# A change to a kernel

A Trainium2 kernel in Tile for eight cores. Each change is traced through the code before it is run; then its result is given, and at the end why.

## The inputs

From the reference program:

~~~python
kernel_name = 'mk_hybrid_d1_jaxref_r4_b17724'
~~~

The reference program's inputs, by name, type and shape, before any split over the cores:

~~~text
L0_attn_a_x: bfloat16 [4, 2048, 256]
L0_attn_a_Wq: bfloat16 [256, 256]
L0_attn_a_Wk: bfloat16 [256, 256]
L0_attn_a_Wv: bfloat16 [256, 256]
L0_attn_a_Wo: bfloat16 [256, 256]
L0_attn_b_Wq: bfloat16 [256, 256]
L0_attn_b_bq: bfloat16 [256]
L0_attn_b_Wk: bfloat16 [256, 256]
L0_attn_b_bk: bfloat16 [256]
L0_attn_b_Wv: bfloat16 [256, 256]
L0_attn_b_bv: bfloat16 [256]
L0_ffn_W_r: bfloat16 [256, 256]
L0_ffn_W_k: bfloat16 [256, 256]
L0_ffn_W_v: bfloat16 [256, 256]
L0_ffn_mu_r: bfloat16 [256]
L0_ffn_mu_k: bfloat16 [256]
~~~

## The kernel

This version passes the check below.

~~~python
import numpy as np
from contextlib import ExitStack
import concourse.bass as bass
import concourse.tile as tile
from concourse import mybir
from concourse.libnrt import CoreAddress
from concourse.replica_groups import get_dma_mask_from_physical, logical_to_physical_core_id
AF = mybir.ActivationFunctionType
ALU = mybir.AluOpType
AX = mybir.AxisListType
f32 = mybir.dt.float32
i32 = mybir.dt.int32
bf = mybir.dt.bfloat16
POOL = mybir.EngineType.Pool
D = 256
T = 2048
NB = 16
EPS = 1e-5
NEG = -30000.0
WARM = 384
def input_shard_spec():
    ab = ("core_a", "core_b")
    return {
        "L0_attn_a_x": (ab, None, None),
        "L0_attn_a_Wq": ("hbm", None),
        "L0_attn_a_Wk": ("hbm", None),
        "L0_attn_a_Wv": ("hbm", None),
        "L0_attn_a_Wo": (None, "hbm"),
    }
def _bf16(a):
    import ml_dtypes
    return np.asarray(a, dtype=ml_dtypes.bfloat16)
def _tables():
    pos = np.arange(T)
    rows = np.stack([np.ones(T), (pos // 8) * 8, pos % 8]).astype(np.float32)
    sel = np.zeros((8, 3, 2, 256), np.float32)
    for r in range(8):
        g = r & 1
        for i in range(8):
            slope = np.float64(2.0) ** (-8.0 * (8 * g + i + 1) / 16)
            slope = np.float64(np.float32(slope))
            parts = []
            rem = slope
            for _ in range(3):
                p = np.float64(_bf16(rem))
                parts.append(p)
                rem = rem - p
            c0 = (i // 4) * 128 + (i % 4) * 32
            for k, p in enumerate(parts):
                sel[r, 0, 0, c0 + 16 + 2 * k] = p
                sel[r, 0, 0, c0 + 17 + 2 * k] = p
                sel[r, 1, 0, c0 + 22 + 2 * k] = -1
                sel[r, 2, 0, c0 + 23 + 2 * k] = -1
                sel[r, 1, 1, c0 + 16 + 2 * k] = 1
                sel[r, 2, 1, c0 + 17 + 2 * k] = 1
                sel[r, 0, 1, c0 + 22 + 2 * k] = p
                sel[r, 0, 1, c0 + 23 + 2 * k] = p
            sel[r, 0, 1, c0 + 28] = 1
    csel = np.zeros((128, 3, 128), np.float32)
    csum = np.zeros((128, 32), np.float32)
    for j in range(4):
        for e, (c1, c2, c3) in enumerate([(-0.5, -2, 0), (-0.5, 0, 0), (-0.5, 2, 0), (0, 0, 0.125)]):
            csel[32 * j : 32 * j + 16, :, 32 * j + 28 + e] = [c1, c2, c3]
        csum[32 * j : 32 * j + 16, j] = 1
    p = np.arange(128)[:, None]
    j = np.arange(128)[None]
    diag = np.where(p > j, NEG, 0.0)
    jj = np.arange(256)[None]
    maskq = np.where((jj >= p) & (jj <= p + 128), 0.0, NEG)
    cc = np.concatenate([np.arange(64), np.arange(128, 192)])[None]
    keep = (cc >= p % 64) & (cc <= p % 64 + 128)
    tabs = np.concatenate([np.eye(128), diag, diag.T, csel.reshape(128, 384), np.where(keep, 0.0, NEG), keep, maskq, csum], axis=1)
    return rows, sel, tabs
def kernel(tc, ins, outs):
    nc = tc.nc
    with ExitStack() as es:
        const = es.enter_context(tc.sbuf_pool(name="const", bufs=1))
        _build(tc, nc, ins, outs[0], es, const)
def _build(tc, nc, ins, out, es, const):
    rows, sel, tabs = _tables()
    pid = nc.sync.partition_id()
    wk = es.enter_context(tc.sbuf_pool(name="wk", bufs=2))
    pp = es.enter_context(tc.sbuf_pool(name="pp", bufs=4))
    ps_s = es.enter_context(tc.psum_pool(name="ps_s", bufs=3))
    ps_m = es.enter_context(tc.psum_pool(name="ps_m", bufs=1))
    def mm(o, l, r, start=True, stop=True, **kw):
        return nc.tensor.matmul(o, l, r, start=start, stop=stop, skip_group_check=True, **kw)
    def ctile(shape, dt, name, tag=None):
        return const.tile(shape, dt, name=name, tag=tag or name)
    def chain(a, b):
        tc.add_manual_dep(a.ins, b.ins.name, mybir.DependencyInfo(
            mybir.DependencyClass.NoSync, mybir.DependencyReason.SCHED_ONLY), reason="concurrent row or column tiles")
    alt = [0, 0]
    fast = [0]
    keep_warm = [1]
    def misc(shape, dt, name):
        alt[1] += 1
        if alt[0] and alt[1] % 2:
            n = int(np.prod(shape[1:])) * (2 if dt == bf else 4)
            assert n <= 2048
            t = ps_s.tile([128, 4096 // (2 if dt == bf else 4)], dt, name=name + "s", tag="s")
            v = t[0 : shape[0], 0 : n // (2 if dt == bf else 4)]
            if len(shape) == 3:
                v = v.rearrange("p (a b) -> p a b", a=shape[1])
            elif len(shape) == 4:
                v = v.rearrange("p (a b c) -> p a b c", a=shape[1], b=shape[2])
            return v
        return ps_m.tile(shape, dt, name=name, tag="misc")
    V, S, G = nc.vector, nc.scalar, nc.gpsimd
    pend = []
    nxt = []
    def s_tile():
        return ps_s.tile([128, 2, 512], f32, name="s")
    def step(emit_s, emit_pv):
        first = nxt.pop() if nxt else s_tile()
        pend.append((emit_pv, emit_s(first, s_tile())))
        if len(pend) > 1:
            return drain(1)
    def run(steps):
        last = None
        for st in steps:
            last = step(*st) or last
        return last
    def heat(v):
        for j in range(4):
            mm(v[32 * j : 32 * j + 32, :], ident[:, 0:32], wsrc[:, 0 : v.shape[-1]], tile_position=(0, 32 * j))
    def warm():
        t = s_tile()
        heat(t[:, 0, 0:WARM])
        nxt.append(t)
    def drain(n=None):
        last = None
        for _ in range(len(pend) if n is None else n):
            f, st = pend.pop(0)
            last = f(st)
        return last
    x_in = ins["L0_attn_a_x"]
    xr = x_in[0].rearrange("(n p) d -> p n d", p=128)
    x_tm = ctile([128, NB, D], bf, "x_tm", "tA")
    wnat = ctile([128, 3, D], bf, "wnat")
    tabt = ctile([128, tabs.shape[1]], bf, "tabt")
    tabh = nc.inline_tensor(np.ascontiguousarray(_bf16(tabs)), name="tb_tabs")
    prow = ctile([3, T], bf, "prow", "tP")
    prh = nc.inline_tensor(_bf16(rows), name="tb_prow")
    selh = nc.inline_tensor(_bf16(sel.reshape(24, 512)), name="tb_sel")
    selt = ctile([3, 2, 256], bf, "selt")
    nc.sync.dma_start(out=x_tm[:, 0:2, :], in_=xr[:, 0:2, :])
    nc.scalar.dma_start(out=x_tm[:, 2:4, :], in_=xr[:, 2:4, :])
    nc.sync.dma_start(out=tabt[:], in_=tabh[:, :])
    for i, nm in enumerate(["Wq", "Wk", "Wv"]):
        [nc.sync, nc.scalar, nc.sync][i].dma_start(out=wnat[:, i, :], in_=ins["L0_attn_a_" + nm][:, :])
    nc.scalar.dma_start(out=prow[:], in_=prh[:, :])
    nc.sync.dma_start(out=selt[:].rearrange("a b c -> a (b c)"), in_=selh[bass.ds(pid * 3, 3), :])
    for i in range(1, 4):
        nc.scalar.dma_start(out=x_tm[:, 4 * i : 4 * i + 4, :], in_=xr[:, 4 * i : 4 * i + 4, :])
    ident = tabt[:, 0:128]
    mneg = tabt[:, 128:256]
    mnegT = tabt[:, 256:384]
    cselt = [tabt[:, 384 + 128 * i : 512 + 128 * i] for i in range(3)]
    maskt = tabt[:, 768:896].rearrange("p (c e) -> p c e", e=64)
    keept = tabt[:, 896:1024].rearrange("p (c e) -> p c e", e=64)
    maskq = tabt[:, 1024:1280]
    csum = tabt[:, 1280:1312]
    wsrc = ctile([128, 512], bf, "wsrc")
    V.memset(wsrc[:], 0.0)
    def rsqrt(var, n, y, tag):
        v = wk.tile([128, 8], f32, name="ve" + tag)
        u = wk.tile([128, 8], f32, name="u" + tag)
        h = wk.tile([128, 8], i32, name="h" + tag)
        v, u, h = v[:, 0:n], u[:, 0:n], h[:, 0:n]
        V.tensor_scalar(v, var, EPS, None, ALU.add)
        V.tensor_scalar(h, v.bitcast(i32), 1, None, ALU.arith_shift_right)
        V.tensor_scalar(y.bitcast(i32), h, -1.0, float(0x5F3759DF), ALU.mult, ALU.add)
        for _ in range(2):
            V.tensor_tensor(u, v, y, ALU.mult)
            V.scalar_tensor_tensor(u, u, -0.5, y, ALU.mult, ALU.mult)
            V.scalar_tensor_tensor(y, u, 1.5, y, ALU.add, ALU.mult)
    def stats(src, mv, tag):
        st = wk.tile([128, 6], f32, name="st" + tag, bufs=4)
        V.bn_stats(st[:], src)
        V.bn_aggr(mv, st[:])
    def ln_blocks(src, n, dst, tag):
        mv = wk.tile([128, 8, 2], f32, name="mv" + tag)
        rs = wk.tile([128, 8], f32, name="rs" + tag)
        for i in range(n):
            stats(src(i), mv[:, i, :], tag)
        rsqrt(mv[:, 0:n, 1], n, rs[:, 0:n], tag)
        for i in range(n):
            V.tensor_scalar(dst(i), src(i), mv[:, i, 0:1], rs[:, i : i + 1], ALU.subtract, ALU.mult)
    wTp = ctile([128, 2, 2, 256], bf, "wTp")
    wvT = ctile([128, 2, 128], bf, "wvT")
    V.memset(wTp[:], 0.0)
    for c in range(2):
        pt = misc([128, 3, 128], bf, "ptw")
        for i in range(3):
            nc.tensor.transpose(pt[:, i, :], wnat[:, i, c * 128 : (c + 1) * 128], ident)
        dq = wTp[:, c, 0, :].rearrange("p (h e) -> p h e", e=32)[:, :, 0:16]
        dk = wTp[:, c, 1, :].rearrange("p (h e) -> p h e", e=32)[:, :, 0:16]
        S.mul(dq, pt[:, 0, :].rearrange("p (h e) -> p h e", e=16), 0.25)
        S.copy(dk, pt[:, 1, :].rearrange("p (h e) -> p h e", e=16))
        S.copy(wvT[:, c, :], pt[:, 2, :])
    wod = ctile([128, 2, 128], bf, "wod")
    woT = ctile([128, D], bf, "woT")
    nc.scalar.dma_start(out=wod[:], in_=ins["L0_attn_a_Wo"][:, :].rearrange("(a p) d -> p a d", p=128))
    xnT = ctile([128, 2, T], bf, "xnT", "tX")
    QTb = ctile([128, 2, T], bf, "QTb", "tQ")
    QTa = ctile([128, 2, T], bf, "QTa", "tU")
    KTa = ctile([128, 2, T], bf, "KTa", "tW")
    Vaug = ctile([128, NB, 8, 32], bf, "Vaug", "tY")
    mpad = ctile([128, 2, 128], bf, "mpad")
    krun = ctile([1, 2, 4], f32, "krun")
    flags = ctile([1, 8], i32, "flags")
    V.memset(krun[:], 0.0)
    yl = [ctile([128, 2, 7, D], bf, "yl0"), ctile([128, 2, 4, D], bf, "yl1")]
    xl = [ctile([128, 7, D], bf, "xl0"), ctile([128, 4, D], bf, "xl1")]
    gath = tc.dram_tile([4, T, D], bf, name="gath")
    G.memset(mpad[:], 0.0)
    G.memset(Vaug[:, :, :, 16:32], 1.0)
    cc = es.enter_context(
        tc.collective(replica_groups=[list(range(8))], shared_outs=[yl[0][:], yl[1][:], gath[:, :, :]], sems=5))
    sem_y = cc.sems[0:2]
    sem_g = cc.sems[2:5]
    def send(arm, target, dst, src, sem):
        base = arm.logical - arm.logical % 8
        ph = logical_to_physical_core_id(base + target)
        pa = CoreAddress.from_physical(ph)
        mask = get_dma_mask_from_physical(arm.pa.phys, ph)
        cc.remote_dma(dst, src, remote_sem=sem, pid=pa.pnc, routing_id=pa.rid, dma_engine_mask=mask)
    def increments(arm, sender, target):
        base = arm.logical - arm.logical % 8
        a = logical_to_physical_core_id(base + sender)
        b = logical_to_physical_core_id(base + target)
        return bin(get_dma_mask_from_physical(a, b)).count("1")
    def max_steps(b, gr, pe_mask):
        w = 128 * (b + 1)
        bs = slice(128 * b, 128 * b + 128)
        col = mpad[:, gr, :].rearrange("p (h e) -> p h e", e=32)[:, :, 28:29]
        for pr in range(2):
            cp = col[:, 2 * pr : 2 * pr + 2, :]
            for k0 in range(0, w, 512):
                kw = min(512, w - k0)
                ts = s_tile()
                for jj in range(2):
                    j = 2 * pr + jj
                    r = slice(32 * j, 32 * j + 32)
                    mm(ts[:, jj, 0:kw], QTb[r, gr, bs], KTa[r, gr, k0 : k0 + kw], tile_position=(32 * j, 0))
                if k0 + kw == w and pe_mask:
                    for jj in range(2):
                        mm(ts[:, jj, kw - 128 : kw], ident, mnegT, start=False)
                elif k0 + kw == w:
                    V.tensor_tensor(ts[:, :, kw - 128 : kw], ts[:, :, kw - 128 : kw],
                                    mnegT.unsqueeze(1).to_broadcast([128, 2, 128]), ALU.add)
                if k0 == 0:
                    V.tensor_reduce(cp, ts[:, :, 0:kw], AX.X, ALU.max, negate=True)
                else:
                    m2 = wk.tile([128, 2, 1], bf, name="m2")
                    V.tensor_reduce(m2[:], ts[:, :, 0:kw], AX.X, ALU.max, negate=True)
                    V.tensor_tensor(cp, cp, m2[:], ALU.min)
            if pr == 0:
                yield
        pc = misc([128, 128], f32, "pcm")
        mm(pc[:], mpad[:, gr, :], ident)
        V.tensor_tensor(QTa[:, gr, bs], pc[:], QTb[:, gr, bs], ALU.add)
        yield
    def true_max(b, gr):
        for _ in max_steps(b, gr, False):
            pass
    def proj(t):
        sl = slice(512 * t, 512 * t + 512)
        xn = wk.tile([128, 4, D], bf, name="xn")
        ln_blocks(lambda i: x_tm[:, 4 * t + i, :], 4, lambda i: xn[:, i, :], "a")
        for c in range(2):
            pt = misc([128, 512], bf, "ptx")
            for i in range(4):
                nc.tensor.transpose(pt[:, i * 128 : (i + 1) * 128], xn[:, i, c * 128 : (c + 1) * 128], ident)
            (S.copy if t < 2 else V.tensor_copy)(xnT[:, c, sl], pt[:])
            yield
        for gr in range(2):
            gs = slice(128 * gr, 128 * gr + 128)
            pq = misc([128, 512], f32, "pq")
            for c in range(2):
                mm(pq[:], wTp[:, c, 0, gs], xnT[:, c, sl], start=c == 0, stop=False)
            mm(pq[:], selt[:, 0, gs], prow[:, sl], start=False)
            S.copy(QTb[:, gr, sl], pq[:])
            yield
            pk = misc([128, 512], f32, "pk")
            for c in range(2):
                mm(pk[:], wTp[:, c, 1, gs], xnT[:, c, sl], start=c == 0, stop=False)
            mm(pk[:], selt[:, 1, gs], prow[:, sl], start=False)
            S.copy(KTa[:, gr, sl], pk[:])
            yield
    def prep_wo():
        for gr in range(2):
            wop = misc([128, D], bf, "wop")
            nc.tensor.transpose(wop[:, 0:128], wod[:, gr, :], ident)
            V.tensor_copy(woT[:, 128 * gr : 128 * gr + 128], wop[:, 0:128])
            yield
    def proj_v(t):
        pv = misc([128, 4, 128], f32, "pv")
        for i in range(4):
            b = 4 * t + i
            for c in range(2):
                mm(pv[:, i, :], xnT[:, c, b * 128 : (b + 1) * 128], wvT[:, c, :], start=c == 0, stop=c == 1)
        S.copy(Vaug[:, 4 * t : 4 * t + 4, :, 0:16], pv[:].rearrange("p b (h e) -> p b h e", e=16))
        yield
    def stat_a(t):
        sl = slice(512 * t, 512 * t + 512)
        mx = wk.tile([128, 2], bf, name="mx")
        for gr in range(2):
            Ps = wk.tile([128, 3, 512], bf, name="P123")
            V.tensor_tensor(Ps[:, 2, :], KTa[:, gr, sl], KTa[:, gr, sl], ALU.mult)
            if t > 0:
                V.tensor_tensor(Ps[:, 1, :], QTb[:, gr, sl], QTb[:, gr, sl], ALU.mult)
                V.tensor_tensor(Ps[:, 0, :], QTb[:, gr, sl], KTa[:, gr, sl], ALU.mult)
            pc = misc([128, 512], f32, "pc")
            lst = [2] if t == 0 else [0, 1, 2]
            for i in lst:
                mm(pc[:], cselt[i], Ps[:, i, :], start=i == lst[0], stop=i == 2)
            if t > 0:
                V.tensor_tensor(QTa[:, gr, sl], pc[:], QTb[:, gr, sl], ALU.add)
            V.tensor_reduce(mx[:, gr : gr + 1], pc[:], AX.X, ALU.max)
            yield
        prw = misc([1, 2, 128], f32, "prw")
        for gr in range(2):
            mm(prw[:, gr, :], mx[:, gr : gr + 1], ident)
        def heads(e):
            return prw[:].rearrange("p g (j e) -> p g j e", e=32)[:, :, :, e]
        V.tensor_tensor(krun[:], krun[:], heads(31), ALU.max)
        if t > 0:
            fa = wk.tile([1, 2, 4], f32, name="fa")
            V.tensor_tensor(fa[:], krun[:], heads(29), ALU.add)
            V.scalar_tensor_tensor(fa[:], fa[:], 68.0 / 74.0, heads(30), ALU.mult, ALU.max)
            fm = wk.tile([1, 1], f32, name="fm")
            V.tensor_reduce(fm[:], fa[:].rearrange("p a b -> p (a b)"), AX.X, ALU.max)
            V.tensor_scalar(flags[:, t - 1 : t], fm[:], 68.0, None, ALU.is_gt)
        yield
    def seq(*gens):
        for g in gens:
            yield from g
    def pull(g, n=1000, until=None):
        for _ in range(n):
            v = next(g, "end")
            if isinstance(v, tuple) or v == "end" or (until and v == until):
                return v
    def drive(steps, g, per=1):
        for st in steps:
            run([st])
            pull(g, per)
    ENG = [mybir.EngineType.PE, mybir.EngineType.DVE]
    def guard_a(t):
        unsafe = nc.values_load(flags[0:1, t - 1 : t], engines=ENG, min_val=0, max_val=1)
        with tc.If(unsafe == 1):
            for gr in range(2):
                for b in range(4 * t, 4 * t + 4):
                    true_max(b, gr)
    atms = {}
    def attn_steps(t):
        atm = wk.tile([128, 4, 128], bf, name="atm")
        atms[t] = atm
        out_ = []
        for gr in range(2):
            accs = []
            for kb in range(4 * t + 4):
                out_.append(a_step(atm, accs, t, gr, kb))
        return out_
    ytms = {}
    def out_proj(t, atm):
        pt = ps_s.tile([128, 8, 128], bf, name="pat", tag="s")
        for b in range(4):
            nc.tensor.transpose(pt[:, b, :], atm[:, b, :], ident)
        aT = wk.tile([128, 4, 128], bf, name="aT")
        V.tensor_copy(aT[:], pt[:, 0:4, :])
        py = ps_s.tile([128, 4, D], f32, name="py", tag="s")
        for b in range(4):
            mm(py[:, b, :], aT[:, b, :], woT[:])
        ytm = wk.tile([128, 4, D], bf, name="ytm")
        ytms[t] = ytm
        V.tensor_copy(ytm[:, 0:2, :], py[:, 0:2, :])
        V.tensor_copy(ytm[:, 2:4, :], py[:, 2:4, :])
    def a_step(atm, accs, qt, gr, kb):
        off = max(0, kb - 4 * qt) * 128
        w = 512 - off
        q0 = qt * 512 + off
        def emit_s(*ts):
            m = None
            for j in (2, 3, 0, 1):
                r = slice(32 * j, 32 * j + 32)
                m0, m = m, mm(ts[j // 2][:, j % 2, 0:w], KTa[r, gr, kb * 128 : (kb + 1) * 128], QTa[r, gr, q0 : q0 + w],
                              tile_position=(32 * j, 0))
                if m0 is not None:
                    chain(m, m0)
            if kb >= 4 * qt:
                for j in range(4):
                    m0, m = m, mm(ts[j // 2][:, j % 2, 0:128], ident, mneg, start=False)
                    chain(m, m0)
            Ps = []
            for pr in range(2):
                P = pp.tile([128, 2, 512], bf, name="P")
                S.activation(P[:, :, 0:w], ts[pr][:, :, 0:w], AF.Exp)
                Ps.append(P)
            return Ps
        def emit_pv(Ps):
            if not accs:
                accs.append(ps_m.tile([128, 512], f32, name="acc", tag="acc"))
            acc = accs[0]
            last = None
            for j in (2, 3, 0, 1):
                m0, last = last, mm(acc[32 * j : 32 * j + 32, off:512], Vaug[:, kb, gr * 4 + j, :], Ps[j // 2][:, j % 2, 0:w],
                          start=kb == 0, stop=kb == 4 * qt + 3, tile_position=(0, 32 * j))
                if m0 is not None:
                    chain(last, m0)
            if kb == 4 * qt + 3:
                with tc.high_priority():
                    ot = wk.tile([128, 512], bf, name="ot")
                    V.tensor_copy(ot[:], acc[:])
                    pt = ps_m.tile([128, 4, 4, 32], bf, name="pto", tag="acc")
                    for b in range(4):
                        nc.tensor.transpose(pt[:, b, :, :], ot[:, b * 128 : (b + 1) * 128], ident)
                    rc = wk.tile([128, 4, 4, 1], f32, name="rc")
                    V.reciprocal(rc[:], pt[:, :, :, 16:17])
                    V.tensor_tensor(
                        atm[:, :, gr * 64 : gr * 64 + 64].rearrange("p b (h e) -> p b h e", e=16),
                        pt[:, :, :, 0:16], rc[:].to_broadcast([128, 4, 4, 16]), ALU.mult)
                    if gr == 1:
                        out_proj(qt, atm)
            elif kb < 4 * qt and keep_warm[0]:
                warm()
            return last
        return emit_s, emit_pv
    def exchange(ts_, wait_seg=None):
        for arm in tc.SwitchCoreId([POOL], n=128):
            r = arm.logical % 8
            g = r & 1
            for t in ts_:
                for tg in range(2):
                    for si, (f, n) in enumerate([(5 * tg, 7), (10 + 2 * tg, 4)]):
                        b0, b1 = max(4 * t, f), min(4 * t + 4, f + n)
                        if b0 < b1:
                            send(arm, r - g + tg, yl[si][:, g, b0 - f : b1 - f, :], ytms[t][:, b0 - 4 * t : b1 - 4 * t, :],
                                 sem_y[0 if t < 3 else 1])
            if wait_seg is not None:
                tot = 0
                for tt in (range(3) if wait_seg == 0 else [3]):
                    for f, n in [(5 * g, 7), (10 + 2 * g, 4)]:
                        if max(4 * tt, f) < min(4 * tt + 4, f + n):
                            tot += increments(arm, r - g, r) + increments(arm, r - g + 1, r)
                cc.wait_inc(sem_y[wait_seg], tot, acquire=[yl[0][:], yl[1][:]] if wait_seg == 0 else [yl[1][:]])
    W = {}
    def prep_weights():
        def load_w(name, eng):
            t = wk.tile([128, 2, D], bf, name="wld", tag="wld", bufs=4)
            eng.dma_start(out=t[:], in_=ins[name][:, :].rearrange("(a p) d -> p a d", p=128))
            return t
        def wT(t, dst_copy):
            for c in range(2):
                pt = misc([128, D], bf, "ptw2")
                for a in range(2):
                    nc.tensor.transpose(pt[:, a * 128 : (a + 1) * 128], t[:, a, c * 128 : (c + 1) * 128], ident)
                dst_copy(c, pt)
                yield
        mu = ctile([128, 2, 2], bf, "mu")
        for i, nm in enumerate(["mu_r", "mu_k"]):
            nc.sync.dma_start(out=mu[:, i, :], in_=ins["L0_ffn_" + nm][:].rearrange("(c p) -> p c", p=128))
        muf = ctile([128, 2, 2, 2], f32, "muf")
        V.tensor_copy(muf[:, :, :, 0], mu[:])
        V.tensor_scalar(muf[:, :, :, 1], mu[:], -1.0, 1.0, ALU.mult, ALU.add)
        for nm, sh in [("wr", [128, 2, 2, D]), ("wk", [128, 2, 2, D]), ("wvf", [128, 2, D]),
                       ("wb", [128, 2, 2, 512]), ("wbv", [128, 2, D]), ("brow", [1, 2, D]), ("bpad", [1, 2, 512]),
                       ("ones", [1, 128]), ("bvb", [128, D])]:
            W[nm] = ctile(sh, bf, "W" + nm)
        W["bcol"] = ctile([128, 2, 4], f32, "Wbcol")
        def scaled(dst, i):
            def f(c, pt):
                for s in range(2):
                    V.tensor_scalar(dst[:, c, s, :], pt[:], muf[:, i, c, s : s + 1], None, ALU.mult)
            return f
        yield from wT(load_w("L0_ffn_W_r", nc.sync), scaled(W["wr"], 0))
        yield from wT(load_w("L0_ffn_W_k", nc.sync), scaled(W["wk"], 1))
        yield from wT(load_w("L0_ffn_W_v", nc.sync), lambda c, pt: V.tensor_scalar(W["wvf"][:, c, :], pt[:], 0.5, None, ALU.mult))
        G.memset(W["wb"][:], 0.0)
        for i, nm in enumerate(["L0_attn_b_Wq", "L0_attn_b_Wk"]):
            t = load_w(nm, nc.sync)
            for c in range(2):
                d = W["wb"][:, i, c, :].rearrange("p (h e) -> p h e", e=32)[:, :, 0:16]
                V.tensor_scalar(d, t[:, c, :].rearrange("p (h e) -> p h e", e=16), 0.25 if i == 0 else 1.0, None, ALU.mult)
        nc.sync.dma_start(out=W["wbv"][:], in_=ins["L0_attn_b_Wv"][:, :].rearrange("(a p) d -> p a d", p=128))
        nc.sync.dma_start(out=W["bvb"][:], in_=ins["L0_attn_b_bv"][:].unsqueeze(0).to_broadcast([128, D]))
        for i, nm in enumerate(["bq", "bk"]):
            nc.sync.dma_start(out=W["brow"][:, i, :], in_=ins["L0_attn_b_" + nm][:].unsqueeze(0))
        bp = W["bpad"]
        G.memset(bp[:], 0.0)
        G.memset(W["ones"][:], 1.0)
        for i in range(2):
            V.tensor_scalar(bp[:, i, :].rearrange("p (h e) -> p h e", e=32)[:, :, 0:16],
                            W["brow"][:, i, :].rearrange("p (h e) -> p h e", e=16), 0.25 if i == 0 else 1.0, None, ALU.mult)
        G.memset(bp[:, 1, :].rearrange("p (h e) -> p h e", e=32)[:, :, 16:17], 1.0)
        pb = misc([128, 8], f32, "pb")
        for i in range(2):
            for hg in range(4):
                mm(pb[:, 4 * i + hg : 4 * i + hg + 1], bp[:, i, hg * 128 : hg * 128 + 128], W["ones"][:, 0:1])
        V.tensor_copy(W["bcol"][:].rearrange("p a b -> p (a b)"), pb[:])
        yield
    def load_xl():
        gs = pid % 2
        xf = x_in[0]
        nc.sync.dma_start(out=xl[0][:], in_=xf[bass.ds(gs * 640, 896), :].rearrange("(n p) d -> p n d", p=128))
        nc.sync.dma_start(out=xl[1][:], in_=xf[bass.ds(gs * 256 + 1280, 512), :].rearrange("(n p) d -> p n d", p=128))
    o_tm = {}
    sqp = ctile([128, 2], bf, "sqp")
    def guard_c(si, c_max):
        pfl = misc([1, 128], f32, "pfl")
        mm(pfl[:], sqp[:, si : si + 1], ident)
        fmc = wk.tile([1, 1], f32, name="fmc")
        V.tensor_reduce(fmc[:], pfl[:], AX.X, ALU.max)
        V.tensor_scalar(flags[:, 4 + si : 5 + si], fmc[:], 60.0 * 60.0, None, ALU.is_gt)
        unsafe = nc.values_load(flags[0:1, 4 + si : 5 + si], engines=ENG, min_val=0, max_val=1)
        with tc.If(unsafe == 1):
            c_max()
    def segment(si, nb, nq, o0, W):
        m = 7 if si == 0 else 4
        sx = str(si)
        x1 = ctile([128, m, D], bf, "x1" + sx, "tA" if si == 0 else "x1" + sx)
        n1 = ctile([128, m, D], bf, "n1" + sx)
        nT = ctile([128, 2, 1 + 128 * m], bf, "nT" + sx)
        kact = ctile([128, 2, 128 * m], bf, "kact" + sx, "tP" if si == 0 else "kact1")
        x2 = ctile([128, m, D], bf, "x2" + sx)
        ob = ctile([128, m, D], bf, "o_tm" + sx)
        o_tm[si] = ob
        if si == 0:
            Qb = ctile([128, 4, 896], bf, "Qb", "tQ")
            Kb = ctile([128, 4, 896], bf, "Kb")
            VL = ctile([128, 7, 16, 32], bf, "VL")
            VU = ctile([128, 7, 16, 32], bf, "VU")
            otb = ctile([128, 4, 768], bf, "otb")
        else:
            halves = []
            for tg in ["tU", "tW", "tY"]:
                t = ctile([128, 4096], bf, "seg1" + tg, tg)
                halves += [t[:, 0:2048], t[:, 2048:4096]]
            Qb, Kb, otb = [h.rearrange("p (a b) -> p a b", a=4) for h in (halves[0], halves[1], halves[5])]
            VL, VU = [h.rearrange("p (a b c) -> p a b c", a=4, b=16) for h in halves[2:4]]
        def pairs(n, f=0):
            return [(b, min(2, n - b)) for b in range(f, n, 2)]
        for ap, val in [(nT[:, :, 0:1], 0.0), (VL[0:64, 0:nb, :, 16:32], 1.0), (VU[64:128, 0:nb, :, 16:32], 1.0),
                        (VL[64:128, 0:nb, :, :], 0.0), (VU[0:64, 0:nb, :, :], 0.0)]:
            tc.keep_in_program_order(G.memset(ap, val))
        mvs = ctile([128, 3, m, 2], f32, "mvs" + sx)
        rss = ctile([128, 3, m], f32, "rss" + sx)
        def evac(dst, src):
            (S.copy if fast[0] else V.tensor_copy)(dst, src)
        def norm_T(k, src, b, n):
            for i in range(b, b + n):
                V.tensor_scalar(n1[:, i, :], src[:, i, :], mvs[:, k, i, 0:1], rss[:, k, i : i + 1], ALU.subtract, ALU.mult)
            pt = misc([128, 2, 256], bf, "ptn")
            for i in range(n):
                for c in range(2):
                    nc.tensor.transpose(pt[:, c, i * 128 : (i + 1) * 128], n1[:, b + i, c * 128 : (c + 1) * 128], ident)
            evac(nT[:, :, 1 + b * 128 : 1 + (b + n) * 128], pt[:, :, 0 : n * 128])
        def groups(n, f=0):
            ps = pairs(n, f)
            return [ps[0:2], ps[2:]] if len(ps) > 2 else [ps]
        def rs_group(k, g):
            f, l = g[0][0], g[-1][0] + g[-1][1]
            rsqrt(mvs[:, k, f:l, 1], l - f, rss[:, k, f:l], "g")
        def ffn_k(b, n):
            t0 = b * 128
            w = n * 128
            pk = misc([128, 2, 256], f32, "pkf")
            for o in range(2):
                k = 0
                for c in range(2):
                    for s in range(2):
                        mm(pk[:, o, 0:w], W["wk"][:, c, s, o * 128 : (o + 1) * 128], nT[:, c, 1 + t0 - s : 1 + t0 - s + w],
                           start=k == 0, stop=k == 3)
                        k += 1
            kr = wk.tile([128, 2, 256], bf, name="kr")
            if fast[0]:
                S.activation(kr[:, :, 0:w], pk[:, :, 0:w], AF.Relu)
            else:
                V.tensor_scalar(kr[:, :, 0:w], pk[:, :, 0:w], 0.0, None, ALU.max)
            V.tensor_tensor(kact[:, :, t0 : t0 + w], kr[:, :, 0:w], kr[:, :, 0:w], ALU.mult)
        def ffn_r(b, n):
            pr = misc([128, 2, D], f32, "prf")
            for i in range(n):
                k = 0
                for c in range(2):
                    for s in range(2):
                        c0 = 1 + (b + i) * 128 - s
                        mm(pr[:, i, :], nT[:, c, c0 : c0 + 128], W["wr"][:, c, s, :], start=k == 0, stop=k == 3)
                        k += 1
            sg = wk.tile([128, 2, D], bf, name="sg", bufs=4)
            with tc.high_priority():
                S.activation(sg[:, 0:n, :], pr[:, 0:n, :], AF.Tanh, scale=0.5)
            return sg
        def ffn_v(b, n, sg, src, dst):
            pv = misc([128, 2, D], f32, "pvf")
            for i in range(n):
                for c in range(2):
                    mm(pv[:, i, :], kact[:, c, (b + i) * 128 : (b + i + 1) * 128], W["wvf"][:, c, :], start=c == 0, stop=c == 1)
            u = wk.tile([128, 2, D], bf, name="uf")
            V.scalar_tensor_tensor(u[:, 0:n, :], sg[:, 0:n, :], 1.0, pv[:, 0:n, :], ALU.add, ALU.mult)
            V.tensor_tensor(dst, u[:, 0:n, :], src[:, b : b + n, :], ALU.add)
        gs_ = groups(nb)
        for g in gs_:
            for b, n in g:
                V.tensor_tensor(x1[:, b : b + n, :], yl[si][:, 0, b : b + n, :], yl[si][:, 1, b : b + n, :], ALU.add)
                V.tensor_tensor(x1[:, b : b + n, :], x1[:, b : b + n, :], xl[si][:, b : b + n, :], ALU.add)
                for i in range(b, b + n):
                    stats(x1[:, i, :], mvs[:, 0, i, :], "g")
                yield None
            rs_group(0, g)
        for g in gs_:
            for b, n in g:
                norm_T(0, x1, b, n)
                yield None
            sgs = []
            for b, n in g:
                ffn_k(b, n)
                yield None
                sgs.append(ffn_r(b, n))
                yield None
            for (b, n), sg in zip(g, sgs):
                ffn_v(b, n, sg, x1, x2[:, b : b + n, :])
                for i in range(b, b + n):
                    stats(x2[:, i, :], mvs[:, 1, i, :], "g")
                yield None
            rs_group(1, g)
        yield "proj"
        np_ = len(pairs(nb))
        sqm = ctile([128, 2, np_], f32, "sqm" + sx)
        for g in gs_:
            for b, n in g:
                norm_T(1, x2, b, n)
                yield None
            for b, n in g:
                w = n * 128
                t0 = 1 + b * 128
                for i, dstt in enumerate([Qb, Kb]):
                    if alt[0] and fast[0]:
                        parts = [(0, 4, ps_s.tile([128, 4, 256], f32, name="pqb", tag="s"))]
                    else:
                        parts = [(0, 2, misc([128, 2, 256], f32, "pqb")), (2, 4, misc([128, 2, 256], f32, "pqb"))]
                    for h0, h1, pq in parts:
                        for hg in range(h0, h1):
                            for c in range(2):
                                mm(pq[:, hg - h0, 0:w], W["wb"][:, i, c, hg * 128 : (hg + 1) * 128], nT[:, c, t0 : t0 + w],
                                   start=c == 0, stop=c == 1)
                        if i == 0 and fast[0]:
                            for hg in range(h0, h1):
                                S.activation(dstt[:, hg, b * 128 : b * 128 + w], pq[:, hg - h0, 0:w], AF.Identity,
                                             bias=W["bcol"][:, i, hg : hg + 1])
                        else:
                            V.tensor_tensor(dstt[:, h0:h1, b * 128 : b * 128 + w], pq[:, :, 0:w],
                                            W["bcol"][:, i, h0:h1].unsqueeze(2).to_broadcast([128, h1 - h0, w]), ALU.add)
                        yield None
                psq = misc([128, 2, 256], f32, "psq")
                for i, dstt in enumerate([Qb, Kb]):
                    sq = wk.tile([128, 4, 256], bf, name="sq")
                    V.tensor_tensor(sq[:, :, 0:w], dstt[:, :, b * 128 : b * 128 + w], dstt[:, :, b * 128 : b * 128 + w], ALU.mult)
                    for hg in range(4):
                        mm(psq[32 * hg : 32 * hg + 32, i, 0:w], csum, sq[:, hg, 0:w], tile_position=(0, 32 * hg))
                V.tensor_reduce(sqm[:, :, b // 2], psq[:, :, 0:w], AX.X, ALU.max)
                yield None
                pv = misc([128, 2, D], f32, "pvb")
                for i in range(n):
                    for c in range(2):
                        mm(pv[:, i, :], nT[:, c, t0 + i * 128 : t0 + (i + 1) * 128], W["wbv"][:, c, :], start=c == 0, stop=c == 1)
                pvr = pv[:, 0:n, :].rearrange("p b (h e) -> p b h e", e=16)
                for dst, r in ((VL, slice(0, 64)), (VU, slice(64, 128))):
                    V.tensor_tensor(dst[r, b : b + n, :, 0:16], pvr[r],
                                    W["bvb"][r].rearrange("p (h e) -> p h e", e=16).unsqueeze(1).to_broadcast([64, n, 16, 16]),
                                    ALU.add)
                yield None
        yield "guard"
        def norms():
            sqr = wk.tile([128, 2], f32, name="sqr")
            V.tensor_reduce(sqr[:], sqm[:], AX.X, ALU.max)
            V.tensor_tensor(sqp[:, si : si + 1], sqr[:, 0:1], sqr[:, 1:2], ALU.mult)
            yield None
        def c_true_max():
            for lb in range(nq):
                k0, k1 = max(lb * 128 - 64, 0), min(lb * 128 + 192, 128 * nb)
                f = k0 - (lb * 128 - 64)
                for hg in range(4):
                    ts = [s_tile(), s_tile()]
                    mp = wk.tile([128, 128], bf, name="mpc")
                    V.memset(mp[:], 0.0)
                    for j in range(4):
                        r = slice(32 * j, 32 * j + 32)
                        mm(ts[j // 2][:, j % 2, 0 : k1 - k0], Qb[r, hg, lb * 128 : lb * 128 + 128], Kb[r, hg, k0:k1],
                           tile_position=(32 * j, 0))
                    for pr in range(2):
                        V.tensor_tensor(ts[pr][:, :, 0 : k1 - k0], ts[pr][:, :, 0 : k1 - k0],
                                        maskq[:, f : f + k1 - k0].unsqueeze(1).to_broadcast([128, 2, k1 - k0]), ALU.add)
                        V.tensor_reduce(mp[:].rearrange("p (h e) -> p h e", e=32)[:, 2 * pr : 2 * pr + 2, 16:17],
                                        ts[pr][:, :, 0 : k1 - k0], AX.X, ALU.max, negate=True)
                    pc = ps_m.tile([128, 128], f32, name="pcc", tag="misc")
                    mm(pc[:], mp[:], ident)
                    V.tensor_tensor(Qb[:, hg, lb * 128 : lb * 128 + 128], pc[:], Qb[:, hg, lb * 128 : lb * 128 + 128], ALU.add)
        x3 = ctile([128, m, D], bf, "x3" + sx, "tA" if si == 0 else "x1" + sx)
        def c_step(accs, a0, a1, hg, b, n, premask):
            w = n * 192
            def emit_s(*ts):
                so = [ts[j // 2][:, j % 2, 0:w].rearrange("p (i c) -> p i c", c=192) for j in range(4)]
                ms = []
                if premask:
                    for j in range(4):
                        ms.append(mm(so[j].rearrange("p i (c e) -> p i c e", e=64)[:, :, 0::2, :], ident,
                                     maskt.unsqueeze(1).to_broadcast([128, n, 2, 64])))
                for kb in range(b, b + n):
                    for h in range(2):
                        k0 = 128 * kb + 64 * h
                        parts = [(0, 192, k0, k0 - 64)]
                        if h == 0 and kb == a0:
                            parts = [(64, 192, k0, k0), (0, 64, 128 * (a1 if a1 < nb else a0), 128 * a1 - 64)]
                        if h == 1 and kb == a1 - 1:
                            parts = [(0, 128, k0, k0 - 64), (128, 192, 128 * max(a0, 1) - 64, 128 * a0)]
                        for x, (c0, c1, kk, qq) in enumerate(parts):
                            for j in range(4):
                                r = slice(32 * j, 32 * j + 32)
                                ms.append(mm(so[j][64 * h : 64 * h + 64, kb - b, c0:c1], Kb[r, hg, kk : kk + 64],
                                             Qb[r, hg, qq : qq + c1 - c0], start=not premask and kb == b and x == 0,
                                             tile_position=(32 * j, 64 * h)))
                for m0, m1 in zip(ms, ms[1:]):
                    chain(m1, m0)
                Ps = []
                for pr in range(2):
                    P = pp.tile([128, 2, 512], bf, name="P")
                    Pf = P[:].rearrange("p a b -> p (a b)")[:, 0 : 2 * w]
                    S.activation(Pf.rearrange("p (a b) -> p a b", a=2), ts[pr][:, :, 0:w], AF.Exp)
                    if not premask:
                        Pm = Pf.rearrange("p (a c e) -> p a c e", c=3, e=64)[:, :, 0::2, :]
                        V.tensor_tensor(Pm, Pm, keept.unsqueeze(1).to_broadcast([128, 2 * n, 2, 64]), ALU.mult)
                    Ps.append(Pf.rearrange("p (a i c) -> p a i c", a=2, c=192))
                return Ps
            def emit_pv(Ps):
                if not accs:
                    accs.append(ps_m.tile([128, 512], f32, name="acc", tag="acc"))
                acc = accs[0]
                ms = []
                for kb in range(b, b + n):
                    first, end = kb == a0, kb == a1 - 1
                    q0 = (kb - a0) * 128
                    mms = [(VL, kb, 64 if first else 0, 192, q0 if first else q0 - 64),
                           (VU, kb, 0, 128 if end else 192, q0)]
                    if first and a1 < nb:
                        mms.append((VL, a1, 0, 64, 128 * (a1 - a0) - 64))
                    if end and a0 > 0:
                        mms.append((VU, a0 - 1, 128, 192, 0))
                    for x, (vt, vb, c0, c1, qs) in enumerate(mms):
                        for j in range(4):
                            ms.append(mm(acc[32 * j : 32 * j + 32, qs : qs + c1 - c0], vt[:, vb, hg * 4 + j, :],
                                         Ps[j // 2][:, j % 2, kb - b, c0:c1], start=first and x == 0, tile_position=(0, 32 * j)))
                for m0, m1 in zip(ms, ms[1:]):
                    chain(m1, m0)
                last = ms[-1]
                if b + n == a1:
                    (S.copy if hg % 2 else V.tensor_copy)(otb[:, hg, a0 * 128 : a1 * 128], acc[:, 0 : (a1 - a0) * 128])
                    if hg == 3:
                        for l in range(a0, a1):
                            c_out(l)
                return last
            return emit_s, emit_pv
        def c_out(lb):
            pt = misc([128, 4, 4, 32], bf, "ptc")
            for hg in range(4):
                nc.tensor.transpose(pt[:, hg, :, :], otb[:, hg, lb * 128 : (lb + 1) * 128], ident)
            rc = wk.tile([128, 4, 4, 1], f32, name="rcb")
            V.reciprocal(rc[:], pt[:, :, :, 16:17])
            y = wk.tile([128, 4, 4, 16], bf, name="yb")
            V.tensor_tensor(y[:], pt[:, :, :, 0:16], rc[:].to_broadcast([128, 4, 4, 16]), ALU.mult)
            V.tensor_tensor(x3[:, lb, :], y[:].rearrange("p a b c -> p (a b c)"), x2[:, lb, :], ALU.add)
            stats(x3[:, lb, :], mvs[:, 2, lb, :], "g")
        def c_steps(premask):
            out_ = []
            for a0 in range(0, nq, 4 if si == 0 else 2):
                a1 = min(a0 + (4 if si == 0 else 2), nq)
                for hg in range(4):
                    accs = []
                    for b in range(a0, a1, 2):
                        out_.append(c_step(accs, a0, a1, hg, b, min(2, a1 - b), premask))
            return out_
        yield c_steps, c_true_max, norms
        for g in groups(nq) if si == 0 else [[p] for p in pairs(nq)]:
            rs_group(2, g)
            for b, n in g:
                norm_T(2, x3, b, n)
                yield None
            sgs = []
            for b, n in g:
                f = max(b, o0)
                ffn_k(f, b + n - f)
                yield None
                sgs.append(ffn_r(f, b + n - f))
                yield None
            for (b, n), sg in zip(g, sgs):
                f = max(b, o0)
                ffn_v(f, b + n - f, sg, x3, ob[:, f : b + n, :])
                yield None
    def gather(part):
        si = min(part, 2) // 2
        for arm in tc.SwitchCoreId([POOL], n=128):
            r = arm.logical % 8
            g = r & 1
            l0, l1 = [[(0, 4), (1, 4)], [(4, 6), (4, 6)], [(1, 3), (1, 4)]][part][g]
            f = [5 * g, 10 + 2 * g][si]
            send(arm, 0, gath[r // 2, (f + l0) * 128 : (f + l1) * 128, :].rearrange("(n p) d -> p n d", p=128),
                 o_tm[si][:, l0:l1, :], sem_g[part])
            if r == 0:
                cc.wait_inc(sem_g[part], sum(increments(arm, s, 0) for s in range(8)), acquire=[gath[:, :, :]])
                for lo, hi in [[(0, 4), (6, 9)], [(4, 6), (9, 11)], [(11, 16)]][part]:
                    nc.gpsimd.dma_start(out=out[:, lo * 128 : hi * 128, :], in_=gath[:, lo * 128 : hi * 128, :])
    for _ in range(14):
        t = s_tile()
        mm(t[:, 0, :], wsrc[:, 0:128], wsrc[:])
    def exact(gr):
        for b in range(4):
            yield from max_steps(b, gr, True)
    alt[0] = 1
    pull(proj(0))
    pull(proj(1))
    pull(stat_a(0))
    pull(stat_a(1))
    pull(proj_v(0))
    pull(proj_v(1))
    guard_a(1)
    alt[0] = 0
    st = attn_steps(1)
    run(st[:1])
    ge = seq(exact(0), exact(1))
    g = seq(prep_wo(), proj(2), proj_v(2), stat_a(2))
    for k, c in enumerate(st[1:]):
        run([c])
        pull(ge, 1)
        if k % 2:
            pull(g, 1)
    pull(ge)
    st = attn_steps(0)
    run(st[:1])
    exchange([1])
    drive(st[1:-1], g)
    pull(g)
    guard_a(2)
    run(st[-1:])
    st = attn_steps(2)
    run(st[:1])
    exchange([0])
    load_xl()
    g = seq(proj(3), proj_v(3), stat_a(3), prep_weights())
    drive(st[1:-1], g)
    pull(g)
    keep_warm[0] = 1
    guard_a(3)
    run(st[-1:])
    st = attn_steps(3)
    run(st[:1])
    exchange([2], wait_seg=0)
    g0 = segment(0, 7, 6, 0, W)
    keep_warm[0] = 0
    alt[0] = 1
    pull(g0, 5)
    run(st[1:7])
    nm = None
    for k, a in enumerate(st[7:-1]):
        run([a])
        for _ in range(2):
            if nm is None:
                if pull(g0, 1, until="guard") == "guard":
                    c0, c0_max, norms0 = pull(g0)
                    nm = norms0()
            else:
                pull(nm, 1)
    if nm is None:
        pull(g0, until="guard")
        c0, c0_max, norms0 = pull(g0)
        nm = norms0()
    pull(nm)
    run(st[-1:])
    drain()
    exchange([3], wait_seg=1)
    guard_c(0, c0_max)
    fast[0] = 1
    g1 = segment(1, 4, 4, 1, W)
    steps = c0(True)
    run(steps[:3])
    pull(g1, 2)
    nm = None
    for k, c in enumerate(steps[3:-1]):
        run([c])
        for _ in range(4):
            if nm is None:
                if pull(g1, 1, until="guard") == "guard":
                    c1, c1_max, norms1 = pull(g1)
                    nm = norms1()
    if nm is None:
        pull(g1, until="guard")
        c1, c1_max, norms1 = pull(g1)
        nm = norms1()
    pull(nm)
    guard_c(1, c1_max)
    run(steps[-1:])
    c1 = c1(True)
    run(c1[:1])
    pull(g0, 3)
    for i, c in enumerate(c1[1:]):
        run([c])
        pull(g0, 2)
        if i == 4:
            gather(0)
        if i == 5:
            pull(g1, 1)
    drain()
    pull(g0)
    gather(1)
    pull(g1)
    gather(2)
~~~

## The check

Each version is built for the chip and then run in the instruction-level simulator with its race detector on. The run must end, and the outputs must be finite and agree with the reference within bounds. A version can fail by a data race, a semaphore race, a deadlock, NaN or inf, wrong values, a read of memory that it has not written, or a refusal by the build. The simulator fills memory that was never written with NaN and refuses most reads of bytes that still belong to an earlier tile. Tile gives a tile its slot at its first write; tiles of one tag take their slots in the order in which the code first writes them, while other ready work may be reordered; a deadlock over slots is found when the kernel is built.

## Change 1, to the kernel above

~~~diff
--- before.py
+++ after.py
@@ -17,7 +17,7 @@
 NB = 16
 EPS = 1e-5
 NEG = -30000.0
-WARM = 384
+WARM = 512
 def input_shard_spec():
     ab = ("core_a", "core_b")
     return {
@@ -423,7 +423,7 @@
                         pt[:, :, :, 0:16], rc[:].to_broadcast([128, 4, 4, 16]), ALU.mult)
                     if gr == 1:
                         out_proj(qt, atm)
-            elif kb < 4 * qt and keep_warm[0]:
+            if (kb < 4 * qt and keep_warm[0]) or (keep_warm[0] == 2 and (kb < 4 * qt + 3 or gr == 0)):
                 warm()
             return last
         return emit_s, emit_pv
@@ -825,6 +825,7 @@
     pull(proj_v(1))
     guard_a(1)
     alt[0] = 0
+    keep_warm[0] = 2
     st = attn_steps(1)
     run(st[:1])
     ge = seq(exact(0), exact(1))
@@ -842,6 +843,7 @@
     pull(g)
     guard_a(2)
     run(st[-1:])
+    keep_warm[0] = 1
     st = attn_steps(2)
     run(st[:1])
     exchange([0])
~~~

### Trace

1. The hunks. (a) `WARM` goes from 384 to 512, which widens `t[:, 0, 0:WARM]` in `warm()`, an s-tag PSUM tile. (b) The `elif` in `emit_pv` becomes a separate `if` with an extra clause for `keep_warm[0] == 2`, so more s tiles are warmed and pushed on `nxt`. (c) `keep_warm[0] = 2` is set before `attn_steps(1)`. (d) `keep_warm[0] = 1` is set after the last step of `attn_steps(0)`. No semaphore, DMA or SBUF shape changes.

2. Width 512. The s tile is `[128, 2, 512]` f32, so `t[:, 0, 0:512]` is 2048 bytes, exactly one bank. The PSUM page limits a matmul output to 512 fp32 in one bank, so it is legal. The operand `wsrc[:, 0:512]` is `[128, 512]` and `V.memset(wsrc[:], 0.0)` fills all of it. Outputs are at partitions 32j with `tile_position=(0, 32 * j)`, so column tile and start partition match.

3. Does a heated tile spoil the scores? The next step pops it as `ts[0]`. Head j=0 writes columns 0:w of half 0 with `start=True`, which clears the written-bits of the bank and overwrites. The new consumers are diagonal steps, w = 512, 384, 256, 128. The mask matmul over 0:128 has `start=False` and follows the j=0 score by `chain`, so it adds to scores and not to heat. `S.activation` reads only 0:w. The zeros beyond w are never read. Heat and score share the bank, but both are TensorE writes, and heat uses all rows, so it shares sub-arrays with row tile 0; the tensor page has matmuls start and complete in program order. That closes wrong values and a row-tile collision here.

4. When does `warm()` run? Mode 2, t=1 (qt=1): gr=0 at kb 0..7; gr=1 at kb 0..6; at gr=1, kb=7 both clauses are false. For t=0: gr=0 at kb 0..3, gr=1 at kb 0..2, none at kb=3. With mode 1 or 0 the second clause is false, and the first requires kb < 4*qt, which excludes kb = 4*qt+3; this equals the old `elif`.

5. Can `nxt` grow or strand a tile? `step` pops one before it emits, then `drain(1)` runs one `emit_pv`, which pushes at most one. In t=1, step 1 drains step 0 and pushes; step 15 pops and pushes for step 14. First step of t=0 pops that, drains step 15 of t=1 and pushes none. At t=0, step 7 pops and drains step 6 (gr=1, kb=2), pushing while mode is still 2. Then mode 1; the first step of t=2 pops it and drains step 7, no push. So `nxt` is empty there, never above one.

6. Slots: ps_s has 3 slots of two banks, 6 banks, plus misc and acc, 8 in all, unchanged. Middle trip k in t=1, first-write order: second_k, heat t_(k+1), `ts` of `max_steps`, second_(k+1). When `ts` wants a slot, first_k and second_k are released by the exps of step k, which need only scores. second_(k+1) then takes the other. Exp k+1 frees the rest. No cycle.

7. Does `out_proj` meet a held tile? It allocates `pat` and `py` when gr=1 ends, and step 5 shows `nxt` empty there: the new step's two score tiles free through their exps. One further case: the warm at gr=0, kb=4*qt+3 follows `pto`, which uses tag `acc` in ps_m, so the s tag is not involved.

8. A new situation: `guard_a(2)`. After `drive(st[1:-1], g)` at t=0, step 6 drained step 5 and pushed a heated tile, which stays live across `tc.If`. Inside, `true_max` has one `ts` at a time, written by PE and reduced by DVE before its release; with one slot held two remain, enough to rotate. Its `pcm` comes from misc with `alt[0]` 0, so ps_m. The held tile's heat comes before the If, its consumer after it, and nothing within the If waits on that consumer. The accumulator already lives across this If in the same manner.

9. `pull(ge)` after the t=1 loop runs the 16th yield with one heated tile held. Exp of t=0's first step needs `QTa` from `exact(0)`, which the t=1 loop has already run to its end; the 16th yield is the last of `exact(1)` and has a single `ts`, for which two other slots are left. That also closes.

10. Forecast: nothing found. The riskiest new access is the heated tile held over the If in `guard_a(2)`; it is closed by `max_steps` having a single live `ts = s_tile()` and by `first = nxt.pop() if nxt else s_tile()` consuming the tile afterwards. A pass is expected.

Verdict before the run: it passes the check (chance of passing: 92 in 100).

### Result

The version deadlocked.

~~~text
concourse.bass_interp.DeadlockException: Deadlock detected!
Tile s_1616 (needed by I-1615, BassTileConditionalBlock from kernel.py::352) is waiting for a slot of tag 's' (without tag= or offset=, a tile's tag is its name) of pool 'ps_s' (bufs=3); only 1 of that tag's slots is held (by s_1599), but this control-flow block can't start until as many are free as its body uses.
If the tiles on a line above must be live at the same time, raise bufs= for their tag or give some of them another tag.
Core 0, ins I-1913, InstMatmult from kernel.py::87 deadlocked waiting for instruction I-1903, InstMatmult from kernel.py::87 to start in instruction I-1913
Core 0, ins I-1914, InstMatmult from kernel.py::87 deadlocked waiting for instruction I-1903, InstMatmult from kernel.py::87 to start in instruction I-1914
Core 0, ins I-1919, InstMatmult from kernel.py::87 deadlocked waiting for instruction I-1903, InstMatmult from concourse/kernels/
~~~

## Trying a fix

The message says that tile s_1616, needed by conditional block I-1615 at kernel.py::352, wants tag `s` of `ps_s` (bufs=3). Only s_1599 is held, but the block cannot start until as many slots are free as its body uses. Likely this is `guard_a(2)`: `true_max` rotates many `ts` tiles over all three slots. In `drive(st[1:-1], g)` at t=0, step 6 pops one heated tile, then drains step 5 (gr=1, kb=1); the new mode-2 clause warms another. Only step 7, after the If, pops it, so block and tile wait for each other. The I-1913 and I-1914 lines follow; the last line is cut. A repair can leave `nxt` empty at the If. Other guards already do. Suspending mode 2 for that one drain keeps every other added warm.

~~~diff
--- before.py
+++ after.py
@@ -840,7 +840,10 @@
     run(st[:1])
     exchange([1])
-    drive(st[1:-1], g)
+    drive(st[1:-2], g)
+    keep_warm[0] = 1
+    drive(st[-2:-1], g)
     pull(g)
     guard_a(2)
+    keep_warm[0] = 2
     run(st[-1:])
     keep_warm[0] = 1
~~~

Step 6 pops the tile warmed by step 5 and pushes none, because `kb < 4 * qt` is false at qt=0. All three `s` slots can then free before `guard_a(2)`, as in the passing kernel. Step 7 allocates both tiles and warms one, which the first step of t=2 consumes. The remaining risk is a hidden slot cycle among the extra heats and the `ts` tiles of `exact`, but those have no control block around them. Chance of passing: 91 in 100.

The patched version passed the check.

The patched version passed, which bears out the heated tile held into `guard_a(2)`; it was not run on a chip. The patch cures the fault for the check, where the build now completes. It gives up one warm, the drain of gr=1, kb=1 at t=0, and keeps the width of 512 and the other added warms. The printed code shows no other guard that needs the same mending.

## Why change 1 failed

The deciding rule is the one that the message states: a conditional block starts only when as many slots of a tag are free as its body uses. The held slot frees after the last step's exp, whose scores cannot pass the If: heads 2 and 3 first write the step's second tile, behind the body's tiles in tag order, and `chain` puts heads 0 and 1 behind them. Before the change `kb < 4 * qt`, never true at qt=0, protected this guard.

On a chip. The build stops while the instructions are being ordered, so no program exists and nothing reaches a chip.

The trace in hindsight. Step 8 went wrong. It found the right place, the heated tile that "stays live across `tc.If`", and then closed it with "with one slot held two remain, enough to rotate". That treated the body's tiles as taking slots one by one once the If is running. It did not ask whether the block may start with a slot held.

Its remark that nothing within the If waits on the consumer is true but beside the point: the If itself waits for the slot that the consumer frees. The comparison with the accumulator fails too, because `acc` has its own tag, which the body does not use.

Step 10 named this as the riskiest access and closed it with the same reasoning. The counts in step 5 hold. Step 3 has a harmless slip: not all the new consumers are diagonal steps. The tiles warmed at gr=0, kb=6 and 7 of t=1 are popped at gr=1, kb=0 and 1, and the last one of t=0 goes to the first step of t=2; all three have w = 512.

To carry over. When a change lets a tile stay live across a `tc.If` and be consumed after it, compare the free slots of its tag before the block with the number the body uses: here a body with many tiles of a three-slot tag needed all three free to start.
